# A change to a kernel

A Trainium2 kernel in raw Bass for eight cores. Each change is traced through the code before it is run; then its result is given, and at the end why.

## The inputs

From the reference program:

~~~python
kernel_name = 'mk_macaron_d1_jaxref_1024_85dbb9'
def setup_inputs(seed: int = 0):
    np.random.seed(seed)
    _w = jnp.asarray
    def _L0_attn_setup():
        import jax, jax.numpy as jnp
        import numpy as np
        key = jax.random.key(seed)
        kx, kt = jax.random.split(key)
        b, n, d = (4, 4096, 1024)
        x = jax.random.normal(kx, (b, n, d), dtype=jnp.float32)
        t = jax.random.normal(kt, (n, d), dtype=jnp.float32)
        return {'x': x, 't': t}
    _L0_attn_in = _L0_attn_setup()
    def _L0_ffn_setup():
        import jax, jax.numpy as jnp
        import numpy as np
        DIM = 1024
        HIDDEN = 3072
        SCALE = 1.0 / 127.0
        def _dequant(w_int, dtype):
            return w_int.astype(dtype) * jnp.asarray(SCALE, dtype)
        key = jax.random.key(seed)
        k_x, k_g, k_u, k_d = jax.random.split(key, 4)
        x = jax.random.normal(k_x, (4, 2048, DIM), dtype=jnp.float32)
        w_gate = jax.random.randint(k_g, (HIDDEN, DIM), -127, 128, dtype=jnp.int32)
        w_up = jax.random.randint(k_u, (HIDDEN, DIM), -127, 128, dtype=jnp.int32)
        w_down = jax.random.randint(k_d, (DIM, HIDDEN), -127, 128, dtype=jnp.int32)
        return {'x': x, 'w_gate': w_gate, 'w_up': w_up, 'w_down': w_down}
    _L0_ffn_in = _L0_ffn_setup()
    _d = {
        "L0_attn_x": _L0_attn_in["x"],
        "L0_attn_t": _L0_attn_in["t"],
        "L0_ffn_w_gate": _L0_ffn_in["w_gate"],
        "L0_ffn_w_up": _L0_ffn_in["w_up"],
        "L0_ffn_w_down": _L0_ffn_in["w_down"],
    }
    _x0 = _d["L0_attn_x"]
    _d["L0_attn_x"] = jax.random.normal(jax.random.fold_in(jax.random.key(seed), 1), (8, 8192, 1024), dtype=_x0.dtype)
    del _x0
    return _d
~~~

## The kernel

This version passes the check below.

~~~python
import contextlib
import math
import numpy as np
import ml_dtypes
import concourse.bass as bass
import concourse.mybir as mybir
from concourse.bass_utils import run_bass_kernel_spmd
F32 = mybir.dt.float32
BF16 = mybir.dt.bfloat16
I32 = mybir.dt.int32
AF = mybir.ActivationFunctionType
ALU = mybir.AluOpType
SEQ, DIM, HID, KLEN = 8192, 1024, 3072, 4096
P = 128
SCALE = float(np.float32(1.0 / 127.0))
EPS = 1e-5
MAGIC = 0x5F3759DF
NTILE = SEQ // P
NBLK = NTILE // 4
NCH = DIM // P
NHT = HID // P
NGRP = NCH
NFFT, NS, NR = 12288, 48, 96
S1E = P // 8
S2E = NS // 4
I1E = P // 8
I2E = 16
WCH = 4
def _host_constants():
    p = np.arange(P)
    n1p = 2 * (p & 63) + (p >> 6)
    s = np.arange(NS)
    n = np.arange(P)
    ang = 2 * np.pi * np.outer(p & 63, s + 0.5) / NR
    c_f = np.concatenate([np.cos(ang), -np.sin(ang)], axis=1)
    g = np.exp(-2j * np.pi * (n1p[:, None, None] * (s[None, :, None] + 0.5) / NFFT
                              + n1p[:, None, None] * n[None, None, :] / P))
    c_g = np.stack([g.real, g.imag], axis=2)
    a = 2 * np.pi * np.outer(n, n) / P
    c_w = np.concatenate([np.cos(a), np.sin(a)], axis=1)
    th = 2 * np.pi * (s[:, None, None] + 0.5) * (n[None, :, None] + 128 * np.arange(64)[None, None, :]) / NFFT
    c_h = np.zeros((P, P, 64))
    c_h[0:NS], c_h[NS:NR] = (2.0 / NFFT) * np.cos(th), (-2.0 / NFFT) * np.sin(th)
    return {k: np.ascontiguousarray(v.reshape(P, -1)).astype(ml_dtypes.bfloat16)
            for k, v in (("c_f", c_f), ("c_g", c_g), ("c_w", c_w), ("c_h", c_h))}
class Step:
    def __init__(self, sem):
        self.sem, self.n = sem, 0
    def up(self, ins):
        ins.then_inc(self.sem, 1)
        self.n += 1
class Kernel:
    def __init__(self):
        nc = self.nc = bass.Bass("TRN2", target_bir_lowering=False)
        d = nc.dram_tensor
        self.xw = d("xw", [NTILE, P, DIM], F32, kind="ExternalInput").ap()
        self.tw = d("tw", [NGRP, 2, 32, 64 * P], F32, kind="ExternalInput").ap()
        self.w_h = {k: d("w" + k, [P, NHT * DIM], I32, kind="ExternalInput").ap() for k in "gud"}
        self.c_in = {k: d(k, list(v.shape), BF16, kind="ExternalInput").ap()
                     for k, v in _host_constants().items()}
        self.out_h = d("out", [NTILE, P, DIM], F32, kind="ExternalOutput").ap()
        self.s_w = {k: d("s_w" + k, [P, NHT * DIM], BF16, kind="Internal").ap() for k in "gud"}
        self.s_that = d("s_that", [NGRP, P, 2 * NS * P], BF16, kind="Internal").ap()
        self.s_x1 = d("s_x1", [NGRP, P, 64, P], BF16, kind="Internal").ap()
        self.s_win = d("s_win", [NGRP, P, 64, P], BF16, kind="Internal").ap()
        self.s_x2 = d("s_x2", [NTILE, P, DIM], BF16, kind="Internal").ap()
        self.place()
    def at(self, name, cols, dtype, off):
        size = cols * (2 if dtype == BF16 else 4)
        assert off % 64 == 0 and off >= 17408 and off + size <= 229368, (name, off, size)
        return self.nc.alloc_sbuf_tensor_at(name, [P, cols], dtype, offset=off).ap()
    def place(self):
        self.w = {"g": self.at("wg_sb", NHT * DIM, BF16, 17408),
                  "u": self.at("wu_sb", NHT * DIM, BF16, 66560),
                  "d": self.at("wd_sb", NHT * DIM, BF16, 115712)}
        self.hid = self.at("hid", NHT * 512, BF16, 164864)
        self.xb = [self.at("xb0", 4 * DIM, BF16, 203776), self.at("xb1", 4 * DIM, BF16, 189440)]
        self.lnout = [self.at(f"lnout{i}", DIM, BF16, 197632 + 2048 * i) for i in range(3)]
        self.res = [self.at(f"res{i}", 512, F32, 197632 + 2048 * i) for i in range(3)]
        self.ln = self.at("ln", 4 * DIM, BF16, 211968)
        self.xnT = self.at("xnT", NCH * 512, BF16, 220160)
        self.bst = [self.at("bst0", 4 * 12, F32, 228352), self.at("bst1", 4 * 12, F32, 228544)]
        self.mv = [self.at("mv0", 8, F32, 228736), self.at("mv1", 8, F32, 228800)]
        self.rs = [self.at("rs0", 4, F32, 228864), self.at("rs1", 4, F32, 228928)]
        self.var = [self.at("var0", 4, F32, 228992), self.at("var1", 4, F32, 229056)]
        self.tmp = [self.at("tmp0", 4, F32, 229120), self.at("tmp1", 4, F32, 229184)]
        self.tg = self.at("tg_sb", NS * 2 * P, BF16, 115712)
        self.tf = self.at("tf_sb", NR, BF16, 140288)
        self.twin = self.at("twin", 64 * P, BF16, 140480)
        self.tB = self.at("tB", P * 3 * NS, BF16, 156864)
        self.tX = [self.at(f"tX{i}", 2048, BF16, 193792 + 4096 * i) for i in (0, 1)]
        self.g = self.at("g_sb", NS * 2 * P, BF16, 17408)
        self.f = self.at("f_sb", NR, BF16, 41984)
        self.B = self.at("B", P * 3 * NS, BF16, 42176)
        self.win = self.at("win", 64 * P, BF16, 79040)
        self.T = [self.at(f"T{i}", 2048, BF16, 95424 + 4096 * i) for i in range(3)]
        self.X = [self.at(f"X{i}", 2048, BF16, 107712 + 4096 * i) for i in (0, 1)]
        self.pq = [self.at("pq0", 2048, BF16, 115904), self.at("pq1", 2048, BF16, 120000)]
        self.Z = self.at("Z", P * P, BF16, 124096)
        self.x1 = self.at("x1", 64 * P, BF16, 156864)
        self.yh = self.at("yh", 3 * NS * P + 64 * P, BF16, 173248)
        self.wi = self.at("wi_sb", 2 * P, BF16, 226496)
    def build(self):
        nc = self.nc
        with contextlib.ExitStack() as st:
            self.pair = [st.enter_context(nc.psum_tensor(f"pair{i}", [P, 1024], F32)) for i in range(4)]
            self.pb = [self.pair[i // 2][:, (i % 2) * 512:(i % 2 + 1) * 512] for i in range(8)]
            def sem(name):
                return st.enter_context(nc.semaphore(name))
            self.vs = sem("vec_step")
            self.tc_in, self.t_in = sem("tc_in"), sem("t_in")
            self.t_s1, self.t_s1v, self.t_s1s = sem("t_s1"), sem("t_s1v"), sem("t_s1s")
            self.t_neg, self.c_neg = sem("t_neg"), sem("c_neg")
            self.t_s2, self.t_s2v, self.t_s2s = sem("t_s2"), sem("t_s2v"), sem("t_s2s")
            self.th_out = [sem("th_out0"), sem("th_out1")]
            self.w_in = {k: [sem(f"w{k}_in{q}") for q in range(WCH)] for k in "gud"}
            self.w_back = {k: [sem(f"w{k}_back{q}") for q in range(WCH)] for k in "gud"}
            self.w_dump = sem("w_dump")
            self.fs = {}
            for t in ("f1", "f3"):
                self.fs[t] = {k: sem(t + k) for k in (
                    "x_in0", "x_in1", "ln", "tr", "gate", "up", "silu", "hid", "down", "ev",
                    "o0", "o1", "o2", "x1_out", "l2")}
            self.c_cst, self.c_hw = sem("c_cst"), sem("c_hw")
            self.win_in, self.x1_in, self.x2_out = sem("win_in"), sem("x1_in"), sem("x2_out")
            self.th_in = [sem(f"th_in{i}") for i in range(3)]
            self.c_s1, self.c_b = sem("c_s1"), sem("c_b")
            self.c_s2, self.c_x, self.c_mul = sem("c_s2"), sem("c_x"), sem("c_mul")
            self.c_i1, self.c_zv, self.c_zs = sem("c_i1"), sem("c_zv"), sem("c_zs")
            self.c_i2, self.c_x2 = sem("c_i2"), sem("c_x2")
            with nc.Block() as block:
                block.tensor(self.tensor_program)
                block.vector(self.vector_program)
                block.scalar(self.scalar_program)
                block.gpsimd(self.gpsimd_program)
                block.sync(self.sync_program)
        return nc
    def gpsimd_program(self, g):
        s = self.fs["f1"]
        for grp in range(NGRP):
            if grp:
                g.wait_ge(self.t_s1, S1E * grp)
            for l in (0, 1):
                g.dma_start(out=self.twin[64 * l:64 * l + 32, :], in_=self.tw[grp, l, :, :]).then_inc(self.t_in, 16)
            if grp == 0:
                self.load_x(g, 0)
            if grp < WCH:
                self.cast_weight(g, "g", grp)
                self.cast_weight(g, "u", grp)
        for half in (0, 1):
            g.wait_ge(self.th_out[half], 16 * 3 * NGRP)
        self.load_x(g, 1)
        for q in range(WCH):
            self.cast_weight(g, "d", q)
        for i in range(2, NBLK):
            g.wait_ge(s["x1_out"], 64 * (i - 1))
            g.wait_ge(s["l2"], 4 * (i - 1))
            self.load_x(g, i)
        for grp in range(NGRP):
            if grp == 0:
                g.wait_ge(s["x1_out"], 64 * NBLK)
                g.wait_ge(s["down"], 8 * NBLK)
            else:
                g.wait_ge(self.x2_out, 16 * grp)
            g.dma_start(out=self.x1[:, :], in_=self.s_x1[grp, :, :, :].rearrange("p j c -> p (j c)")
                        ).then_inc(self.x1_in, 16)
            g.wait_ge(self.c_x2, I2E * (grp + 1))
            g.dma_start(out=self.s_x2.rearrange("j p d -> p j d")[:, :, grp * P:(grp + 1) * P],
                        in_=self.x1.rearrange("p (j c) -> p j c", j=64)).then_inc(self.x2_out, 16)
    def load_x(self, g, i):
        g.dma_start(out=self.xb[i % 2].rearrange("p (j c) -> p j c", j=4),
                    in_=self.xw[4 * i:4 * i + 4, :, :].rearrange("j p c -> p j c")
                    ).then_inc(self.fs["f1"]["x_in%d" % (i % 2)], 16)
    def cast_weight(self, g, k, q):
        n = NHT * DIM // WCH
        g.dma_start(out=self.w[k][:, q * n:(q + 1) * n], in_=self.w_h[k][:, q * n:(q + 1) * n]
                    ).then_inc(self.w_in[k][q], 16)
    def sync_program(self, sy):
        sy.dma_start(out=self.tg[:, :], in_=self.c_in["c_g"][:, :]).then_inc(self.tc_in, 16)
        sy.dma_start(out=self.tf[:, :], in_=self.c_in["c_f"][:, :]).then_inc(self.tc_in, 16)
        for grp in range(NGRP):
            for ck in range(6):
                sy.wait_ge(self.t_s2v, 6 * grp + ck + 1)
                sy.wait_ge(self.t_s2s, 6 * grp + ck + 1)
                sy.dma_start(out=self.s_that[grp, :, ck * 2048:(ck + 1) * 2048], in_=self.tX[ck % 2][:, :]
                             ).then_inc(self.th_out[ck % 2], 16)
            if grp == 0:
                self.transposes(sy, "f1", 0)
        self.ffn_sync(sy, "f1")
        self.conv_sync(sy)
        self.ffn_sync(sy, "f3")
        s = self.fs["f3"]
        for slot in range(3):
            sy.wait_ge(s["o%d" % slot], 16 * ((8 * NBLK - slot + 2) // 3))
    def transposes(self, sy, tag, i):
        s = self.fs[tag]
        xt = self.xnT.rearrange("p (c s) -> p c s", c=NCH)
        if i:
            sy.wait_ge(s["up"], NHT * i)
        for k in range(4):
            sy.wait_ge(s["ln"], 4 * i + k + 1)
            sy.dma_start_transpose(xt[:, :, k * P:(k + 1) * P], self.ln[:, k * DIM:(k + 1) * DIM]
                                   ).then_inc(s["tr"], 16)
    def ffn_sync(self, sy, tag):
        s = self.fs[tag]
        f1 = tag == "f1"
        if not f1:
            self.load_x2(sy, 0)
            self.load_x2(sy, 1)
            self.transposes(sy, tag, 0)
        for i in range(NBLK):
            if f1 and i:
                self.store_ln2(sy, i - 1)
            if f1 and i == 1:
                n = NHT * DIM // WCH
                for k in "gud":
                    for q in range(WCH):
                        sy.wait_ge(self.w_in[k][q], 16)
                        sy.dma_start(out=self.s_w[k][:, q * n:(q + 1) * n], in_=self.w[k][:, q * n:(q + 1) * n]
                                     ).then_inc(self.w_dump, 16)
            if i + 1 < NBLK:
                self.transposes(sy, tag, i + 1)
            for k in range(8):
                m = 8 * i + k
                if f1 and k % 2 == 1:
                    j = 4 * i + k // 2
                    sy.wait_ge(s["ev"], m + 1)
                    sy.dma_start(out=self.s_x1.rearrange("g p j c -> p j g c")[:, j, :, :],
                                 in_=self.xb[i % 2][:, (k // 2) * DIM:(k // 2 + 1) * DIM].rearrange(
                                     "p (g c) -> p g c", g=NGRP)).then_inc(s["x1_out"], 16)
                if not f1:
                    sy.wait_ge(s["ev"], m + 1)
                    sy.dma_start(out=self.out_h[4 * i + k // 2, :, (k % 2) * 512:(k % 2 + 1) * 512],
                                 in_=self.res[m % 3][:, :]).then_inc(s["o%d" % (m % 3)], 16)
            if not f1 and i + 2 < NBLK:
                self.load_x2(sy, i + 2)
        if f1:
            self.store_ln2(sy, NBLK - 1)
    def load_x2(self, sy, i):
        sy.dma_start(out=self.xb[i % 2].rearrange("p (j d) -> p j d", j=4),
                     in_=self.s_x2[4 * i:4 * i + 4, :, :].rearrange("j p d -> p j d")).then_inc(self.fs["f3"]["x_in%d" % (i % 2)], 16)
    def store_ln2(self, sy, i):
        s = self.fs["f1"]
        for k in range(4):
            m = 4 * i + k
            sy.wait_ge(s["l2"], m + 1)
            sy.dma_start(out=self.s_win.rearrange("g p j c -> p j g c")[:, m, :, :],
                         in_=self.lnout[m % 3].rearrange("p (g c) -> p g c", g=NGRP)).then_inc(s["o%d" % (m % 3)], 16)
    def conv_sync(self, sy):
        s = self.fs["f1"]
        sy.wait_ge(self.w_dump, 16 * 3 * WCH)
        sy.dma_start(out=self.g[:, :], in_=self.c_in["c_g"][:, :]).then_inc(self.c_cst, 16)
        sy.dma_start(out=self.f[:, :], in_=self.c_in["c_f"][:, :]).then_inc(self.c_cst, 16)
        for slot in range(3):
            sy.wait_ge(s["o%d" % slot], 16 * ((4 * NBLK - slot + 2) // 3))
        self.load_win(sy, 0)
        sy.wait_ge(s["down"], 8 * NBLK)
        sy.wait_ge(s["tr"], 64 * NBLK)
        for ck in range(3):
            self.load_that(sy, 0, ck)
        sy.dma_start(out=self.yh[:, 3 * NS * P:], in_=self.c_in["c_h"][:, :]).then_inc(self.c_hw, 16)
        sy.dma_start(out=self.wi[:, :], in_=self.c_in["c_w"][:, :]).then_inc(self.c_hw, 16)
        sy.wait_ge(self.c_s1, S1E)
        self.load_win(sy, 1)
        for grp in range(NGRP):
            for ck in range(3, 6):
                sy.wait_ge(self.c_mul, 6 * grp + ck - 2)
                self.load_that(sy, grp, ck)
            if grp + 1 < NGRP:
                for ck in range(3):
                    sy.wait_ge(self.c_mul, 6 * grp + ck + 4)
                    self.load_that(sy, grp + 1, ck)
            if grp + 2 < NGRP:
                sy.wait_ge(self.c_s1, S1E * (grp + 2))
                self.load_win(sy, grp + 2)
        n = NHT * DIM // WCH
        sy.wait_ge(self.c_s2, S2E * NGRP)
        for q in range(WCH):
            sy.dma_start(out=self.w["g"][:, q * n:(q + 1) * n], in_=self.s_w["g"][:, q * n:(q + 1) * n]
                         ).then_inc(self.w_back["g"][q], 16)
        sy.wait_ge(self.c_mul, 6 * NGRP)
        for q in range(WCH):
            sy.dma_start(out=self.w["u"][:, q * n:(q + 1) * n], in_=self.s_w["u"][:, q * n:(q + 1) * n]
                         ).then_inc(self.w_back["u"][q], 16)
        sy.wait_ge(self.c_i2, I2E * NGRP)
        sy.wait_ge(self.x2_out, 16 * NGRP)
        for q in range(WCH):
            sy.dma_start(out=self.w["d"][:, q * n:(q + 1) * n], in_=self.s_w["d"][:, q * n:(q + 1) * n]
                         ).then_inc(self.w_back["d"][q], 16)
    def load_win(self, sy, grp):
        sy.dma_start(out=self.win[:, :], in_=self.s_win[grp, :, :, :].rearrange("p j c -> p (j c)")
                     ).then_inc(self.win_in, 16)
    def load_that(self, sy, grp, ck):
        sy.dma_start(out=self.T[ck % 3][:, :], in_=self.s_that[grp, :, ck * 2048:(ck + 1) * 2048]
                     ).then_inc(self.th_in[ck % 3], 16)
    def tensor_program(self, t):
        t.wait_ge(self.tc_in, 32)
        for grp in range(NGRP):
            self.t_group_tensor(t, grp)
        self.ffn_tensor(t, "f1")
        t.wait_ge(self.c_cst, 32)
        self.s1_tensor(t, 0)
        t.wait_ge(self.c_hw, 32)
        for grp in range(NGRP):
            self.s2_tensor(t, grp)
            if grp + 1 < NGRP:
                self.s1_tensor(t, grp + 1)
            self.inverse_tensor(t, grp)
        self.ffn_tensor(t, "f3")
    def t_group_tensor(self, t, grp):
        winv = self.twin.rearrange("p (j c) -> p j c", j=64)
        Bv = self.tB.rearrange("p (a k c) -> p a k c", a=3, c=P)
        gv = self.tg.rearrange("p (s a q) -> p s a q", s=NS, a=2)
        t.wait_ge(self.t_in, 32 * (grp + 1))
        for e in range(S1E):
            pb = self.pair[2 + e % 2]
            u = S1E * grp + e
            if u >= 2:
                t.wait_ge(self.t_s1s if e % 2 == 0 else self.t_s1v, (u - 2) // 2 + 1)
            for c in range(8 * e, 8 * e + 8):
                o = (c % 8 // 4) * 512 + c % 4 * NR
                for l in (0, 1):
                    ins = t.matmul(pb[64 * l:64 * l + 64, o:o + NR], winv[64 * l:64 * l + 32, :, c],
                                   self.tf[64 * l:64 * l + 32, :], start=True, stop=True,
                                   tile_position=(64 * l, 64 * l))
            ins.then_inc(self.t_s1, 1)
        for e in range(S2E):
            u = S2E * grp + e
            if e in (0, 3):
                t.wait_ge(self.t_neg, 2 * grp + (1 if e == 0 else 2))
            if u >= 2:
                t.wait_ge(self.t_s2s if e % 2 == 0 else self.t_s2v, (u - 2) // 2 + 1)
            self.s2_matmuls(t, self.pair[e % 2], gv, Bv, e).then_inc(self.t_s2, 1)
    def s2_matmuls(self, t, pb, gv, Bv, e):
        for sq in range(4):
            k = 4 * e + sq
            o = pb[:, 256 * sq:256 * sq + 256]
            t.matmul(o, gv[:, k, 0, :], Bv[:, 1:3, k, :], start=True, stop=False)
            ins = t.matmul(o, gv[:, k, 1, :], Bv[:, 0:2, k, :], start=False, stop=True)
        return ins
    def ffn_tensor(self, t, tag):
        s = self.fs[tag]
        f1 = tag == "f1"
        w_in = self.w_in if f1 else self.w_back
        wg = self.w["g"].rearrange("p (h c q) -> p h c q", h=NHT, c=NCH)
        wu = self.w["u"].rearrange("p (h c q) -> p h c q", h=NHT, c=NCH)
        wd = self.w["d"].rearrange("p (h d) -> p h d", h=NHT)
        xt = self.xnT.rearrange("p (c s) -> p c s", c=NCH)
        hid = self.hid.rearrange("p (h s) -> p h s", h=NHT)
        pg, pu, pd = self.pb[0:2], self.pb[2:4], self.pb[4:8]
        if f1:
            t.wait_ge(self.t_s1s, S1E // 2 * NGRP)
            t.wait_ge(self.t_s1v, S1E // 2 * NGRP)
            t.wait_ge(self.t_s2s, S2E // 2 * NGRP)
            t.wait_ge(self.t_s2v, S2E // 2 * NGRP)
        else:
            t.wait_ge(self.c_zs, I1E // 2 * NGRP)
            t.wait_ge(self.c_zv, I1E // 2 * NGRP)
            t.wait_ge(self.c_x2, I2E * NGRP)
        for i in range(NBLK):
            t.wait_ge(s["tr"], 64 * (i + 1))
            for ht in range(NHT):
                n = i * NHT + ht
                q = ht % 2
                if i == 0 and ht % 6 == 0:
                    t.wait_ge(w_in["g"][ht // 6], 16)
                if n >= 2:
                    t.wait_ge(s["silu"], n - 1)
                for c in range(NCH):
                    ins = t.matmul(pg[q][:, :], wg[:, ht, c, :], xt[:, c, :], start=(c == 0), stop=(c == NCH - 1))
                ins.then_inc(s["gate"], 1)
                if i == 0 and ht % 6 == 0:
                    t.wait_ge(w_in["u"][ht // 6], 16)
                if n >= 2:
                    t.wait_ge(s["hid"], n - 1)
                for c in range(NCH):
                    ins = t.matmul(pu[q][:, :], wu[:, ht, c, :], xt[:, c, :], start=(c == 0), stop=(c == NCH - 1))
                ins.then_inc(s["up"], 1)
            for k in range(8):
                m = 8 * i + k
                tt, dh = k // 2, k % 2
                if m >= 4:
                    t.wait_ge(s["ev"], m - 3)
                for hc in range(NHT):
                    if i == 0 and k == 0 and hc % 6 == 0:
                        t.wait_ge(w_in["d"][hc // 6], 16)
                    if k == 0 and hc == NHT - 2:
                        t.wait_ge(s["hid"], NHT * (i + 1))
                    ins = t.matmul(pd[k % 4][:, :], hid[:, hc, tt * P:(tt + 1) * P],
                                   wd[:, hc, dh * 512:(dh + 1) * 512], start=(hc == 0), stop=(hc == NHT - 1))
                ins.then_inc(s["down"], 1)
    def s1_tensor(self, t, grp):
        winv = self.win.rearrange("p (j c) -> p j c", j=64)
        t.wait_ge(self.win_in, 16 * (grp + 1))
        if grp == 0:
            t.wait_ge(self.fs["f1"]["ev"], 8 * NBLK)
        if grp >= 2:
            t.wait_ge(self.c_x2, I2E * (grp - 1))
        for e in range(S1E):
            pb = self.pair[2 + e % 2]
            if e >= 2:
                t.wait_ge(self.c_b, S1E * grp + e - 1)
            for c in range(8 * e, 8 * e + 8):
                o = (c % 8 // 4) * 512 + c % 4 * NR
                for l in (0, 1):
                    ins = t.matmul(pb[64 * l:64 * l + 64, o:o + NR], winv[64 * l:64 * l + 64, :, c],
                                   self.f[64 * l:64 * l + 64, :], start=True, stop=True,
                                   tile_position=(64 * l, 64 * l))
            ins.then_inc(self.c_s1, 1)
    def s2_tensor(self, t, grp):
        Bv = self.B.rearrange("p (a k c) -> p a k c", a=3, c=P)
        gv = self.g.rearrange("p (s a q) -> p s a q", s=NS, a=2)
        for e in range(S2E):
            if e in (0, 3):
                t.wait_ge(self.c_neg, 2 * grp + (1 if e == 0 else 2))
            if e >= 2:
                t.wait_ge(self.c_x, S2E * grp + e - 1)
            self.s2_matmuls(t, self.pair[e % 2], gv, Bv, e).then_inc(self.c_s2, 1)
    def inverse_tensor(self, t, grp):
        hv = self.yh[0:NR, 3 * NS * P:].rearrange("p (n q) -> p n q", n=P)
        zv = self.Z.rearrange("p (n c) -> p n c", c=P)
        t.wait_ge(self.c_mul, 6 * (grp + 1))
        for e in range(I1E):
            pb = self.pair[e % 2]
            if e >= 2:
                t.wait_ge(self.c_zs if e % 2 == 0 else self.c_zv, I1E // 2 * grp + (e - 2) // 2 + 1)
            for cq in range(8):
                c = 8 * e + cq
                o = pb[:, cq * P:(cq + 1) * P]
                t.matmul(o, self.yh[:, 3 * NS * c + NS:3 * NS * c + NS + P], self.wi[:, 0:P], start=True, stop=False)
                ins = t.matmul(o, self.yh[:, 3 * NS * c:3 * NS * c + P], self.wi[:, P:2 * P], start=False, stop=True)
            ins.then_inc(self.c_i1, 1)
        t.wait_ge(self.c_zs, I1E // 2 * (grp + 1))
        t.wait_ge(self.c_zv, I1E // 2 * (grp + 1))
        if grp + 1 < NGRP:
            t.wait_ge(self.c_b, S1E * (grp + 2))
        else:
            t.wait_ge(self.c_x2, I2E * grp)
        for e in range(I2E):
            pb = self.pb[4 + e % 4]
            if e >= 4:
                t.wait_ge(self.c_x2, I2E * grp + e - 3)
            for jq in range(4):
                for l in (0, 1):
                    n1 = 2 * (4 * e + jq) + l
                    ins = t.matmul(pb[64 * l:64 * l + 64, jq * P:(jq + 1) * P], hv[:, n1, :], zv[0:NR, n1, :],
                                   start=True, stop=True, tile_position=(0, 64 * l))
            ins.then_inc(self.c_i2, 1)
    def vector_program(self, v):
        st = Step(self.vs)
        for grp in range(NGRP):
            for e in range(1, S1E, 2):
                v.wait_ge(self.t_s1, S1E * grp + e + 1)
                self.s1_copy(v.tensor_copy, self.tB, e).then_inc(self.t_s1v, 1)
            v.wait_ge(self.t_s1v, S1E // 2 * (grp + 1))
            v.wait_ge(self.t_s1s, S1E // 2 * (grp + 1))
            self.negate(v, self.tB, self.t_neg)
            for e in range(1, S2E, 2):
                ck = e // 2
                u = 3 * grp + ck // 2
                v.wait_ge(self.t_s2, S2E * grp + e + 1)
                if u:
                    v.wait_ge(self.th_out[ck % 2], 16 * u)
                self.s2_copy(v.tensor_copy, self.tX[ck % 2], e).then_inc(self.t_s2v, 1)
            if grp == 0:
                self.first_norm(v, "f1", st)
        self.ffn_vector(v, "f1", st)
        for grp in range(NGRP):
            self.conv_vector(v, grp, st)
        v.wait_ge(self.x2_out, 16 * NGRP)
        self.first_norm(v, "f3", st)
        self.ffn_vector(v, "f3", st)
    def s1_copy(self, copy, B, e):
        return copy(B[:, NS * P:].rearrange("p (k b c) -> p k b c", k=NR, c=4)[:, :, 2 * e:2 * e + 2, :],
                    self.pair[2 + e % 2].rearrange("p (b w) -> p b w", b=2)[:, :, 0:4 * NR].rearrange(
                        "p b (c k) -> p k b c", c=4))
    def negate(self, v, B, sem):
        for a, b in ((0, 12 * P), (12 * P, NS * P)):
            v.tensor_scalar(B[:, a:b], B[:, 2 * NS * P + a:2 * NS * P + b], -1.0, None, ALU.mult).then_inc(sem, 1)
    def i1_copy(self, copy, e):
        return copy(self.Z[0:NR, :].rearrange("p (n c) -> p n c", c=P)[:, :, 8 * e:8 * e + 8],
                    self.pair[e % 2][0:NR, :].rearrange("p (c n) -> p n c", c=8))
    def s2_copy(self, copy, X, e):
        return copy(X.rearrange("p (c r s) -> p c r s", c=P, r=2)[:, :, :, 4 * (e % 2):4 * (e % 2) + 4],
                    self.pair[e % 2].rearrange("p (s r c) -> p c r s", s=4, r=2))
    def tile_stats(self, v, st, x, which, k):
        b = self.bst[which][:, 12 * k:12 * k + 12]
        st.up(v.bn_stats(b[:, 0:6], x[:, k * DIM:k * DIM + 512]))
        st.up(v.bn_stats(b[:, 6:12], x[:, k * DIM + 512:(k + 1) * DIM]))
        v.wait_ge(self.vs, st.n)
        st.up(v.bn_aggr(self.mv[which][:, 2 * k:2 * k + 2], b))
    def rsqrt(self, v, st, which):
        mv = self.mv[which].rearrange("p (k two) -> p k two", two=2)
        vv, y, tmp = self.var[which], self.rs[which], self.tmp[which]
        v.wait_ge(self.vs, st.n)
        st.up(v.tensor_scalar(vv[:, :], mv[:, :, 1], 1.0, EPS, ALU.mult, ALU.add))
        v.wait_ge(self.vs, st.n)
        st.up(v.tensor_single_scalar(y.bitcast(I32), vv.bitcast(I32), 1, ALU.logical_shift_right))
        v.wait_ge(self.vs, st.n)
        st.up(v.tensor_scalar(y.bitcast(I32), y.bitcast(I32), -1, MAGIC, ALU.mult, ALU.add))
        for _ in range(3):
            v.wait_ge(self.vs, st.n)
            st.up(v.tensor_mul(tmp, y, y))
            v.wait_ge(self.vs, st.n)
            st.up(v.scalar_tensor_tensor(tmp, tmp, -0.5, vv, ALU.mult, ALU.mult))
            v.wait_ge(self.vs, st.n)
            st.up(v.scalar_tensor_tensor(y, tmp, 1.5, y, ALU.add, ALU.mult))
        v.wait_ge(self.vs, st.n)
    def apply(self, v, out, x, which, k):
        return v.tensor_scalar(out, x[:, k * DIM:(k + 1) * DIM], self.mv[which][:, 2 * k:2 * k + 1],
                               self.rs[which][:, k:k + 1], ALU.subtract, ALU.mult)
    def first_norm(self, v, tag, st):
        s = self.fs[tag]
        v.wait_ge(s["x_in0"], 16)
        for k in range(4):
            self.tile_stats(v, st, self.xb[0], 0, k)
        self.rsqrt(v, st, 0)
        for k in range(4):
            self.apply(v, self.ln[:, k * DIM:(k + 1) * DIM], self.xb[0], 0, k).then_inc(s["ln"], 1)
    def ffn_vector(self, v, tag, st):
        s = self.fs[tag]
        f1 = tag == "f1"
        def ln2(i, k):
            m = 4 * i + k
            if m >= 3:
                v.wait_ge(s["o%d" % (m % 3)], 16 * (m // 3))
            self.apply(v, self.lnout[m % 3][:, :], self.xb[i % 2], 1, k).then_inc(s["l2"], 1)
        for i in range(NBLK):
            xn = self.xb[(i + 1) % 2]
            for ht in range(NHT):
                n = i * NHT + ht
                h = self.hid[:, ht * 512:(ht + 1) * 512]
                v.wait_ge(s["silu"], n + 1)
                v.wait_ge(s["up"], n + 1)
                v.tensor_mul(h, h, self.pb[2 + ht % 2][:, :]).then_inc(s["hid"], 1)
                if f1 and i and ht == 0:
                    self.rsqrt(v, st, 1)
                if f1 and i and 1 <= ht <= 4:
                    ln2(i - 1, ht - 1)
                if i + 1 < NBLK:
                    if ht == 14:
                        v.wait_ge(s["x_in%d" % ((i + 1) % 2)], 16 * ((i + 1) // 2 + 1))
                    if 14 <= ht <= 17:
                        self.tile_stats(v, st, xn, 0, ht - 14)
                    if ht == 18:
                        self.rsqrt(v, st, 0)
                        v.wait_ge(s["tr"], 64 * (i + 1))
                    if 19 <= ht <= 22:
                        k = ht - 19
                        self.apply(v, self.ln[:, k * DIM:(k + 1) * DIM], xn, 0, k).then_inc(s["ln"], 1)
            x = self.xb[i % 2]
            for k in range(8):
                m = 8 * i + k
                xh = x[:, k * 512:(k + 1) * 512]
                v.wait_ge(s["down"], m + 1)
                if f1:
                    v.scalar_tensor_tensor(xh, self.pb[4 + k % 4][:, :], 0.5 * SCALE * SCALE, xh,
                                           ALU.mult, ALU.add).then_inc(s["ev"], 1)
                    if k % 2 == 1:
                        v.wait_ge(s["ev"], m + 1)
                        self.tile_stats(v, st, x, 1, k // 2)
                else:
                    if m >= 3:
                        v.wait_ge(s["o%d" % (m % 3)], 16 * (m // 3))
                    v.scalar_tensor_tensor(self.res[m % 3][:, :], self.pb[4 + k % 4][:, :], 0.5 * SCALE * SCALE, xh,
                                           ALU.mult, ALU.add).then_inc(s["ev"], 1)
        if f1:
            self.rsqrt(v, st, 1)
            for k in range(4):
                ln2(NBLK - 1, k)
    def conv_vector(self, v, grp, st):
        if grp == 0:
            v.wait_ge(self.fs["f1"]["x1_out"], 64 * NBLK)
            v.wait_ge(self.fs["f1"]["down"], 8 * NBLK)
            for slot in range(3):
                v.wait_ge(self.fs["f1"]["o%d" % slot], 16 * ((4 * NBLK - slot + 2) // 3))
            v.wait_ge(self.c_b, S1E)
            self.negate(v, self.B, self.c_neg)
        else:
            v.wait_ge(self.c_i1, I1E * grp)
        Pt, Qt = (t.rearrange("p (c r s) -> p c r s", c=P, r=2) for t in self.pq)
        yv = self.yh[:, 0:3 * NS * P].rearrange("p (c a s) -> p c a s", c=P, a=3)
        for ck in range(6):
            n = 6 * grp + ck
            sl = slice(8 * ck, 8 * ck + 8)
            X = self.X[ck % 2].rearrange("p (c r s) -> p c r s", c=P, r=2)
            T = self.T[ck % 3].rearrange("p (c r s) -> p c r s", c=P, r=2)
            v.wait_ge(self.c_x, S2E * grp + 2 * (ck + 1))
            v.wait_ge(self.th_in[ck % 3], 16 * (2 * grp + ck // 3 + 1))
            if n:
                v.wait_ge(self.c_mul, n)
            v.tensor_mul(self.pq[0][:, :], self.X[ck % 2][:, :], self.T[ck % 3][:, :])
            v.tensor_mul(Qt[:, :, 0, :], X[:, :, 0, :], T[:, :, 1, :])
            st.up(v.tensor_mul(Qt[:, :, 1, :], X[:, :, 1, :], T[:, :, 0, :]))
            v.wait_ge(self.vs, st.n)
            v.tensor_sub(yv[:, :, 1, sl], Pt[:, :, 0, :], Pt[:, :, 1, :])
            st.up(v.tensor_add(yv[:, :, 2, sl], Qt[:, :, 0, :], Qt[:, :, 1, :]))
            v.wait_ge(self.vs, st.n)
            v.tensor_scalar(yv[:, :, 0, sl], yv[:, :, 2, sl], -1.0, None, ALU.mult).then_inc(self.c_mul, 1)
        if grp + 1 < NGRP:
            v.wait_ge(self.c_b, S1E * (grp + 2))
            self.negate(v, self.B, self.c_neg)
        for e in range(1, I1E, 2):
            v.wait_ge(self.c_i1, I1E * grp + e + 1)
            self.i1_copy(v.tensor_copy, e).then_inc(self.c_zv, 1)
        v.wait_ge(self.x1_in, 16 * (grp + 1))
        for e in range(I2E):
            v.wait_ge(self.c_i2, I2E * grp + e + 1)
            xs = self.x1[:, e * 512:(e + 1) * 512]
            v.tensor_add(xs, xs, self.pb[4 + e % 4][:, :]).then_inc(self.c_x2, 1)
    def scalar_program(self, s):
        for grp in range(NGRP):
            for e in range(0, S1E, 2):
                s.wait_ge(self.t_s1, S1E * grp + e + 1)
                self.s1_copy(s.copy, self.tB, e).then_inc(self.t_s1s, 1)
            for e in range(0, S2E, 2):
                ck = e // 2
                u = 3 * grp + ck // 2
                s.wait_ge(self.t_s2, S2E * grp + e + 1)
                if u:
                    s.wait_ge(self.th_out[ck % 2], 16 * u)
                self.s2_copy(s.copy, self.tX[ck % 2], e).then_inc(self.t_s2s, 1)
        for half in (0, 1):
            s.wait_ge(self.th_out[half], 16 * 3 * NGRP)
        self.ffn_scalar(s, "f1")
        self.s1_scalar(s, 0)
        for grp in range(NGRP):
            self.conv_scalar(s, grp)
        s.wait_ge(self.x2_out, 16 * NGRP)
        self.ffn_scalar(s, "f3")
    def ffn_scalar(self, sc, tag):
        s = self.fs[tag]
        for n in range(NBLK * NHT):
            ht = n % NHT
            sc.wait_ge(s["gate"], n + 1)
            sc.activation(self.hid[:, ht * 512:(ht + 1) * 512], self.pb[ht % 2][:, :], AF.Silu, scale=SCALE
                          ).then_inc(s["silu"], 1)
    def s1_scalar(self, s, grp):
        if grp == 0:
            s.wait_ge(self.w_dump, 16 * 3 * WCH)
        for e in range(S1E):
            s.wait_ge(self.c_s1, S1E * grp + e + 1)
            self.s1_copy(s.copy, self.B, e).then_inc(self.c_b, 1)
    def conv_scalar(self, s, grp):
        for e in range(S2E):
            ck = e // 2
            n = 6 * grp + ck
            s.wait_ge(self.c_s2, S2E * grp + e + 1)
            if n >= 2:
                s.wait_ge(self.c_mul, n - 1)
            self.s2_copy(s.copy, self.X[ck % 2], e).then_inc(self.c_x, 1)
        if grp + 1 < NGRP:
            self.s1_scalar(s, grp + 1)
        for e in range(0, I1E, 2):
            s.wait_ge(self.c_i1, I1E * grp + e + 1)
            self.i1_copy(s.copy, e).then_inc(self.c_zs, 1)
_NC = {}
def kernel(L0_attn_x, L0_attn_t, L0_ffn_w_gate, L0_ffn_w_up, L0_ffn_w_down):
    x = np.asarray(L0_attn_x)
    if "nc" not in _NC:
        _NC["nc"] = Kernel().build()
    def tokens(a, n2):
        return a.reshape(n2, 64, 2, DIM).transpose(1, 2, 0, 3)
    t = tokens(np.asarray(L0_attn_t, dtype=np.float32), 32)
    t = t.reshape(64, 2, 32, NGRP, P).transpose(3, 1, 2, 0, 4)
    wt = [np.asarray(w, dtype=np.int32).reshape(NHT, P, NCH, P).transpose(3, 0, 2, 1)
          for w in (L0_ffn_w_gate, L0_ffn_w_up)]
    wd = np.asarray(L0_ffn_w_down, dtype=np.int32).reshape(DIM, NHT, P).transpose(2, 1, 0)
    base = {"tw": np.ascontiguousarray(t.reshape(NGRP, 2, 32, 64 * P)),
            "wg": np.ascontiguousarray(wt[0].reshape(P, -1)),
            "wu": np.ascontiguousarray(wt[1].reshape(P, -1)),
            "wd": np.ascontiguousarray(wd.reshape(P, -1))}
    base.update(_host_constants())
    in_maps = []
    for c in range(8):
        m = dict(base)
        m["xw"] = np.ascontiguousarray(tokens(x[c].astype(np.float32), 64).reshape(NTILE, P, DIM))
        in_maps.append(m)
    res = run_bass_kernel_spmd(_NC["nc"], in_maps, core_ids=list(range(8)))
    outs = []
    for c in range(8):
        o = res.results[c]["out"].reshape(64, 2, 64, DIM)
        outs.append(o.transpose(2, 0, 1, 3).reshape(SEQ, DIM))
    return np.stack(outs, axis=0).astype(np.float32)
~~~

## The check

Each version is built for the chip and then run in the instruction-level simulator with its race detector on. The run must end, and the outputs must be finite and agree with the reference within bounds. A version can fail by a data race, a semaphore race, a deadlock, NaN or inf, wrong values, a read of memory that it has not written, or a refusal by the build. The simulator fills memory that was never written with NaN and refuses most reads of bytes that still belong to an earlier tile.

## Change 1, to the kernel above

~~~diff
--- before.py
+++ after.py
@@ -122,7 +122,8 @@
                     "x_in0", "x_in1", "ln", "tr", "gate", "up", "silu", "hid", "down", "ev",
                     "o0", "o1", "o2", "x1_out", "l2")}
             self.c_cst, self.c_hw = sem("c_cst"), sem("c_hw")
-            self.win_in, self.x1_in, self.x2_out = sem("win_in"), sem("x1_in"), sem("x2_out")
+            self.win_in, self.x1_in = sem("win_in"), sem("x1_in")
+            self.x2_out = [sem(f"x2_out{q}") for q in range(4)]
             self.th_in = [sem(f"th_in{i}") for i in range(3)]
             self.c_s1, self.c_b = sem("c_s1"), sem("c_b")
             self.c_s2, self.c_x, self.c_mul = sem("c_s2"), sem("c_x"), sem("c_mul")
@@ -161,12 +162,15 @@
                 g.wait_ge(s["x1_out"], 64 * NBLK)
                 g.wait_ge(s["down"], 8 * NBLK)
             else:
-                g.wait_ge(self.x2_out, 16 * grp)
+                for q in range(4):
+                    g.wait_ge(self.x2_out[q], 16 * grp)
             g.dma_start(out=self.x1[:, :], in_=self.s_x1[grp, :, :, :].rearrange("p j c -> p (j c)")
                         ).then_inc(self.x1_in, 16)
-            g.wait_ge(self.c_x2, I2E * (grp + 1))
-            g.dma_start(out=self.s_x2.rearrange("j p d -> p j d")[:, :, grp * P:(grp + 1) * P],
-                        in_=self.x1.rearrange("p (j c) -> p j c", j=64)).then_inc(self.x2_out, 16)
+            for q in range(4):
+                g.wait_ge(self.c_x2, I2E * grp + 4 * (q + 1))
+                g.dma_start(out=self.s_x2.rearrange("j p d -> p j d")[:, 16 * q:16 * q + 16, grp * P:(grp + 1) * P],
+                            in_=self.x1[:, 16 * q * P:16 * (q + 1) * P].rearrange("p (j c) -> p j c", j=16)
+                            ).then_inc(self.x2_out[q], 16)
     def load_x(self, g, i):
         g.dma_start(out=self.xb[i % 2].rearrange("p (j c) -> p j c", j=4),
                     in_=self.xw[4 * i:4 * i + 4, :, :].rearrange("j p c -> p j c")
@@ -205,9 +209,17 @@
         s = self.fs[tag]
         f1 = tag == "f1"
         if not f1:
+            sy.wait_ge(self.c_i2, I2E * NGRP)
             self.load_x2(sy, 0)
+            self.transposes(sy, tag, 0)
+            n = NHT * DIM // WCH
+            for q in range(WCH):
+                if q == 3:
+                    for piece in range(4):
+                        sy.wait_ge(self.x2_out[piece], 16 * NGRP)
+                sy.dma_start(out=self.w["d"][:, q * n:(q + 1) * n], in_=self.s_w["d"][:, q * n:(q + 1) * n]
+                             ).then_inc(self.w_back["d"][q], 16)
             self.load_x2(sy, 1)
-            self.transposes(sy, tag, 0)
         for i in range(NBLK):
             if f1 and i:
                 self.store_ln2(sy, i - 1)
@@ -237,6 +249,7 @@
         if f1:
             self.store_ln2(sy, NBLK - 1)
     def load_x2(self, sy, i):
+        sy.wait_ge(self.x2_out[i // 4], 16 * NGRP)
         sy.dma_start(out=self.xb[i % 2].rearrange("p (j d) -> p j d", j=4),
                      in_=self.s_x2[4 * i:4 * i + 4, :, :].rearrange("j p d -> p j d")).then_inc(self.fs["f3"]["x_in%d" % (i % 2)], 16)
     def store_ln2(self, sy, i):
@@ -282,11 +295,6 @@
         for q in range(WCH):
             sy.dma_start(out=self.w["u"][:, q * n:(q + 1) * n], in_=self.s_w["u"][:, q * n:(q + 1) * n]
                          ).then_inc(self.w_back["u"][q], 16)
-        sy.wait_ge(self.c_i2, I2E * NGRP)
-        sy.wait_ge(self.x2_out, 16 * NGRP)
-        for q in range(WCH):
-            sy.dma_start(out=self.w["d"][:, q * n:(q + 1) * n], in_=self.s_w["d"][:, q * n:(q + 1) * n]
-                         ).then_inc(self.w_back["d"][q], 16)
     def load_win(self, sy, grp):
         sy.dma_start(out=self.win[:, :], in_=self.s_win[grp, :, :, :].rearrange("p j c -> p (j c)")
                      ).then_inc(self.win_in, 16)
@@ -467,7 +475,6 @@
         self.ffn_vector(v, "f1", st)
         for grp in range(NGRP):
             self.conv_vector(v, grp, st)
-        v.wait_ge(self.x2_out, 16 * NGRP)
         self.first_norm(v, "f3", st)
         self.ffn_vector(v, "f3", st)
     def s1_copy(self, copy, B, e):
@@ -626,7 +633,8 @@
         self.s1_scalar(s, 0)
         for grp in range(NGRP):
             self.conv_scalar(s, grp)
-        s.wait_ge(self.x2_out, 16 * NGRP)
+        for q in range(4):
+            s.wait_ge(self.x2_out[q], 16 * NGRP)
         self.ffn_scalar(s, "f3")
     def ffn_scalar(self, sc, tag):
         s = self.fs[tag]
~~~

### Trace

1. The diff, hunk by hunk.
 - `build`: `x2_out` becomes a list of four semaphores, one per 16-row piece of `s_x2`.
 - `gpsimd_program`: four waits before each `x1` reload; the one store becomes four, each with its own `c_x2` threshold and semaphore.
 - `ffn_sync`, f3: a `c_i2` wait, load of block 0, transposes of block 0, four loads of `w["d"]` (the last behind all `x2_out`), then load of block 1.
 - `load_x2`: a wait on `x2_out[i // 4]`.
 - `conv_sync`: loses its waits on `c_i2` and `x2_out` and the `w["d"]` loads.
 - `vector_program`: loses the `x2_out` wait before `first_norm`.
 - `scalar_program`: waits on all four.

2. Names and count. Uses of `x2_out` in the old code are the gpsimd loop, `conv_sync`, vector and scalar. All are rewritten or removed, so no list reaches `wait_ge`. The kernel's semaphores add up to 89 (w_in and w_back 24, fs 30, the others 35), below the 256 on the core, of which some are reserved. Index `i // 4` for i = 0..15 gives 0..3.

3. Do the four stores carry finished data? Vector writes `xs = self.x1[:, e * 512:(e + 1) * 512]` and increments `c_x2` once per e. Piece q takes columns 2048q to 2048(q+1), which are e = 4q..4q+3. Group 0: q=0 waits 4 (e=0..3 done), q=3 waits 16. Group 3: q=1 waits 48+8=56, which is e=7. Group 7: q=3 waits 112+16=128. Only Vector increments `c_x2`, so each threshold names one e. Vector meanwhile adds into later columns, disjoint from the piece being read.

4. Shapes: source `[128, 2048]` viewed `p j c` with j=16, c=128; destination `[:, 16q:16q+16, grp*128:...]`, also 128x16x128. The partition is dim 0 on the SBUF side. Runs number 2048 over 16 engines, small. Both sides are bf16. Legal.

5. Can `x1` be reloaded while a store still reads it? Before group grp the loop waits `self.x2_out[q], 16 * grp` for every q. Each semaphore gets exactly 16 per group and cannot be raised for group grp before that wait, so only one DMA per semaphore is in flight. That meets the Trainium skill's DMA rule that two in-flight DMAs must not share a semaphore's partial count. Group 1 waits 16, group 4 waits 64, group 7 waits 112; the final value is 128 = 16*NGRP. This closes.

6. `load_x2` reads DRAM rows j = 4i..4i+3, all 1024 columns. Piece i//4 holds rows 16(i//4)..+15: block 3 reads 12..15 (piece 0), block 4 reads 16..19 (piece 1), block 15 reads 60..63 (piece 3). A value of 128 means all eight groups have stored that piece. While block 0 is read, pieces 1..3 may still be written, but those are other j rows. Closed.

7. SBUF overlap of early loads, in bytes.
 - `x1` is 156864..173248.
 - `xb0` is 203776..211968, `xb1` 189440..197632, `ln` 211968..220160, `xnT` 220160..228352: none touches `x1`.
 - All do fall on `yh` (173248..226496) or `wi` (226496..227008). Their last readers are the inverse matmuls; `sy.wait_ge(self.c_i2, I2E * NGRP)` needs 128, the last increment of the last group. The Trainium skill says matmuls complete in program order, so earlier I1 reads are over too. The vector writes of `yh` came before, through `c_mul` on the tensor queue.
 The wait precedes `load_x2(sy, 0)` and thereby every later DMA on sync.

8. `w["d"]` is 115712..164864, chunks of 12288: q0 115712..128000, q1 to 140288, q2 to 152576, q3 152576..164864. Does an early chunk hit `x1`? Only q3 passes 156864, and `if q == 3` waits all four pieces at 128. Chunks 0..2 cover the tail of `X[1]` (to 115904), `pq` and `Z` (124096..156864). `X` and `pq` end with `c_mul` 48, waited before the `w["u"]` loads in `conv_sync`. `Z` is read by the I2 matmuls, covered by `c_i2`; its copies were awaited by the tensor queue through `c_zs` and `c_zv`. Every chunk is clear.

9. The removed vector wait. `first_norm` waits `x_in0` at 16, raised by a load issued after `c_i2` = 128 and `x2_out[0]` = 128. It then writes `ln`, over the `c_h` bytes that the I2 matmuls read; those are ordered by the same chain. `bst`, `mv`, `rs`, `var`, `tmp` lie above 228352. Does Vector later write `x1` bytes before the stores end? `hid` is 164864..189440, which shares 164864..173248 with `x1`. Vector's first `hid` write waits `silu` 1, and Scalar reaches its first Silu only after all four `x2_out` reach 128. Scalar's own Silu writes stand behind the same waits. Closed.

10. Does Tensor depend on a removed wait? In f3 it waits `tr` 64, `w_back`, `c_zs`, `c_zv` and `c_x2` 128, so PSUM pairs 0 and 1 and banks 4..7 are drained. `w_back["d"][q]` still has one DMA of 16 each, awaited at hc = 0, 6, 12, 18. `xnT` is read only after all four transposes give 64.

11. Deadlock? The sync queue reaches `c_i2` after its g and u loads. That count needs Vector, Tensor and Scalar in the last group, plus `x1_in` from gpsimd; none waits on later sync work. `load_x2(0)` waits only gpsimd stores. `transposes(0)` waits `ln` 1..4, which Vector produces after `conv_vector` from `x_in0` alone; block 1 is not needed. Next come the d chunks, with q3 waiting on stores that need only finished `c_x2`. Then `load_x2(1)` has its piece already at 128. Vector wants `x_in1` at ht=14 of block 0, and Tensor wants w d at its first down product; both are issued before the loop, whose first wait is `up` 24 inside `transposes(1)`. In the loop, `load_x2(i + 2)` still follows the `ev` waits of block i, so `xb[i % 2]` is free. No cycle.

12. Two transposing streams? Only sync transposes; the gpsimd stores that may still run beside it are plain DMAs, and the Trainium skill says a transpose next to ordinary DMAs needs nothing.

13. Weighing. No fault is met in the pieces, the waits or the overlaps. The riskiest new access is the reload of `w["d"]` chunk 3 over bytes of `x1` that a store may still be reading; `sy.wait_ge(self.x2_out[piece], 16 * NGRP)` closes it. The forecast is that the version passes.

Verdict before the run: it passes the check (chance of passing: 93 in 100).

### Result

The version passed the check.

## Why change 1 passed

A near version failed with a data race:

~~~text
RaceCondition: Single-core race (core 0)
WRITE(wd_sb_45) without proper synchronization with prior op READ(x1_85) that updates x2_out1 to 128, but this WRITE only waited on x2_out1 >= 112. Both are SDMA packets (numbered per (queue, engine) ring, over the whole run, in the order their producers registered them): prior is packets on SWDGE queue 0 (qPoolDynamic) engines 0,1,2,3,4,5,6,7,8,9,10,11,12,13,14,15 (#81 on engine 0); current is packets on HWDGE queue of SP (qSPDynamicHW) engines 0,1,2,3,4,5,6,7,8,9,10,11,12,13,14,15 (#330 on engine 0): different DMA queues, and nothing but a waited semaphore orders packets across queues. Remed [cut]
[cut]
~~~

From that version to this one:

~~~diff
--- before.py
+++ after.py
@@ -215,4 +215,7 @@
             n = NHT * DIM // WCH
             for q in range(WCH):
+                if q == 3:
+                    for piece in range(4):
+                        sy.wait_ge(self.x2_out[piece], 16 * NGRP)
                 sy.dma_start(out=self.w["d"][:, q * n:(q + 1) * n], in_=self.s_w["d"][:, q * n:(q + 1) * n]
                              ).then_inc(self.w_back["d"][q], 16)
~~~

The place most easily broken is the early reload of `w["d"]` chunk 3. Each chunk is 12288 bytes, so chunk 3 takes 152576..164864, while `x1` starts at 156864. Its store pieces are 4096 bytes each: piece 0 is 156864..160960 and piece 1 is 160960..165056, so the chunk covers all of piece 0 and all but 192 bytes of piece 1.

Piece 0 is already settled by the `load_x2(sy, 0)` wait on `x2_out[0]`. Piece 1 is settled on the sync queue only by the added `sy.wait_ge(self.x2_out[piece], 16 * NGRP)`, which demands 128.

The near version lacks exactly those three lines. Its message names that pair: the write of `wd_sb` against the read of `x1` that raises `x2_out1` to 128, with the write ordered only behind 112. The value 112 likely comes from the gpsimd wait `16 * grp` before group 7's reload of `x1`.

The deciding rule stands in the message and agrees with the Trainium skill: separate DMA queues order nothing, only a waited completion semaphore does. Piece 2 starts at 165056 and piece 3 at 169152, both beyond the chunk; their waits are not needed for it.

On a chip. No chip run of this version is shown, and a pass in the simulator leaves that open.

The trace in hindsight. Step 8 decided it, with `if q == 3` waiting on all four pieces at 128. One slip there: "Chunks 0..2 cover the tail of `X[1]` (to 115904), `pq` and `Z` (124096..156864)". Chunks 0..2 stop at 152576, so the last 4288 bytes of `Z` fall in chunk 3. `sy.wait_ge(self.c_i2, I2E * NGRP)` orders that overlap all the same. The other counts hold on recounting, among them 89 semaphores and the thresholds 56 and 128. No step rested on a guess. The pass settles, for the checker, the early loads of step 7, the dropped vector wait of step 9 and the queue order of step 11.

To carry over. When a reload is moved ahead of a wait that covered a whole buffer, intersect each reload chunk with each piece still being stored, in bytes, and, where the stores are on a different DMA queue, check that the issuing queue is ordered behind the final count of every piece that overlaps.
